# A change to a kernel

A Trainium2 kernel in Tile. Each change is traced through the code before it is run; then its result is given, and at the end why.

## The inputs

The reference program's inputs, by name, type and shape:

~~~text
x: float32 [8, 512, 256]
ctx_1024: float32 [8, 64, 256]
mask_BxSxS2_ik1: int32 [8, 512, 64]
L0_attn_W_q: float32 [256, 256]
L0_attn_W_k: float32 [256, 256]
L0_attn_W_v: float32 [256, 256]
L0_attn_W_o: float32 [256, 256]
L0_attn_W_down_kv: float32 [256, 64]
L0_attn_W_up_k: float32 [64, 256]
L0_attn_W_up_v: float32 [64, 256]
L0_ffn_W_exp: float32 [256, 1024]
L0_ffn_b_exp: float32 [1024]
L0_ffn_up_weights: float32 [10, 512, 2, 2]
L0_ffn_up_bias: float32 [1024]
L0_ffn_down_weights: float32 [10, 512, 2, 2]
L0_ffn_W_con: float32 [1024, 256]
L0_ffn_b_con: float32 [256]
L0_ffn_down_bias: float32 [256]
L1_attn_wq: float32 [1024, 256]
L1_attn_w_kv_down: float32 [128, 256]
L1_attn_w_k_up: float32 [1024, 128]
L1_attn_w_v_up: float32 [1024, 128]
L1_attn_wo: float32 [256, 1024]
L1_xattn_Wq1: float32 [256, 512]
L1_xattn_Wk1: float32 [256, 512]
L1_xattn_Wv1: float32 [256, 512]
L1_xattn_Wk2: float32 [256, 512]
L1_xattn_Wv2: float32 [256, 512]
L1_xattn_Wo: float32 [512, 256]
L1_xattn_bo: float32 [256]
L1_ffn_gamma: float32 [256]
L1_ffn_beta: float32 [256]
L1_ffn_router_w: float32 [8, 256]
L1_ffn_W1: float32 [8, 256, 1024]
L1_ffn_W2: float32 [8, 1024, 256]
~~~

## The kernel

This version passes the check below. Parts that the changes do not touch are left out, as marked.

~~~python
from contextlib import ExitStack, contextmanager
from functools import partial
import numpy as np
import concourse.bass as bass
import concourse.tile as tile
from concourse import mybir
from concourse._compat import with_exitstack
from concourse.masks import make_identity
F32 = mybir.dt.float32
I32 = mybir.dt.int32
AF = mybir.ActivationFunctionType
ALU = mybir.AluOpType
AX = mybir.AxisListType
PSUM = bass.MemoryType.PSUM
P = 128
S = 512
D = 256
S2 = 64
NT = S // P
KC = D // P
NEG = -1.0e30
LN_EPS = 1e-5
SLOT = 2048
BLK = 256
def _pipeline(units, stages, later=None, pieces=1):
    units = list(units)
    for step in range(len(units) + len(stages) - 1):
        for k, stage in enumerate(stages):
            if 0 <= step - k < len(units):
                stage(*units[step - k])
        for _ in range(pieces):
            if later:
                later.pop(0)()
    while later:
        later.pop(0)()
@with_exitstack
def decoder_kernel(ctx: ExitStack, tc: tile.TileContext, a: dict, out: bass.AP):
    nc = tc.nc
    NB = a["x"].shape[0]
    NE = a["mo_w1"].shape[0]
    REGION = NB * S
    NBLK = 2 * REGION // BLK + NE - 1
    ROW = D + NE + 1
    pe, act, dve, pool, sp = nc.tensor, nc.scalar, nc.vector, nc.gpsimd, nc.sync
    const = ctx.enter_context(tc.tile_pool(name="const", bufs=1))
    ring = ctx.enter_context(tc.tile_pool(name="ring", bufs=8))
    work = ctx.enter_context(tc.tile_pool(name="work", bufs=2))
    pp = {}
    @contextmanager
    def psum(name, s, t, o):
        with (
            tc.tile_pool(name=f"ps_s{name}", bufs=s, space=PSUM) as pp["s"],
            tc.tile_pool(name=f"ps_t{name}", bufs=t, space=PSUM) as pp["t"],
            tc.tile_pool(name=f"ps_o{name}", bufs=o, space=PSUM) as pp["o"],
        ):
            yield
    def phase(name):
        return tc.tile_pool(name=name, bufs=2, side="right", reuse_waits="tile")
    def slot(name):
        return ring.tile([P, SLOT], F32, tag="slot", name=name)
    def s_tile(name):
        return pp["s"].tile([P, 2, 512], F32, tag="s", name=name)
    def t_tile(name):
        return pp["t"].tile([P, 4, P], F32, tag="t", name=name)
    def o_tile(name):
        return pp["o"].tile([P, 512], F32, tag="o", name=name)
    n_evac = [0]
    def evac(dst, src):
        n_evac[0] += 1
        if n_evac[0] % 2:
            dve.tensor_copy(dst, src)
        else:
            act.copy(dst, src)
    ident = const.tile([P, P], F32, name="ident")
    make_identity(nc, ident)
    mhalf = const.tile([P, NT], F32, name="mhalf")
    pool.memset(mhalf, -0.5)
    one = const.tile([1, 1], F32, name="one")
    pool.memset(one, 1.0)
    row16 = const.tile([P, 4], F32, name="row16")
# ... lines 81 to 84 left out
    aug = const.tile([P, 1], F32, name="aug")
    dve.tensor_reduce(aug, row16, AX.X, ALU.add)
    noaug = const.tile([P, 1], F32, name="noaug")
    dve.tensor_scalar(noaug, aug, -1.0, 1.0, ALU.mult, ALU.add)
    xs = [const.tile([P, NT, D], F32, name=f"x{b}") for b in range(NB)]
    def load_x(b):
        sp.dma_start(out=xs[b], in_=a["x"][b].rearrange("(i p) d -> p i d", p=P))
    load_x(0)
    def rows(w):
        return w.rearrange("(c p) n -> p c n", p=P)
    w0 = slot("w0")
# ... lines 96 to 104 left out
    wo0 = const.tile([P, KC, D], F32, name="wo0")
    decay = slot("decay").rearrange("p (i n) -> p i n", i=NT)
    sp.dma_start(out=wkT, in_=rows(a["l0_wkT"]))
    sp.dma_start(out=wvT, in_=rows(a["l0_wvT"]))
    sp.dma_start(out=wdown, in_=rows(a["l0_wdown"]))
    sp.dma_start(out=wq0, in_=rows(a["l0_wq"]))
    sp.dma_start(out=wupk, in_=a["l0_wupk"])
    sp.dma_start(out=wupv, in_=a["l0_wupv"])
    sp.dma_start(out=fall, in_=a["decay"][0].partition_broadcast(P))
    sp.dma_start(out=rise, in_=a["decay"][S - 1].partition_broadcast(P))
# ... lines 115 to 117 left out
    sp.dma_start(out=decay, in_=a["decay"].rearrange("(i p) n -> p i n", p=P))
    sp.dma_start(out=wo0, in_=rows(a["l0_wo"]))
    for b in range(1, NB):
        load_x(b)
    wup = slot("wup").rearrange("p (c n) -> p c n", c=KC)
    wdnT = slot("wdnT").rearrange("p (c n) -> p c n", c=KC)
    sp.dma_start(out=wup, in_=rows(a["ff_wexp"]))
    sp.dma_start(out=wdnT, in_=rows(a["ff_wconT"]))
    upb = const.tile([P, 8], F32, name="upb")
    sp.dma_start(out=upb, in_=a["ff_upb"].rearrange("(c p) -> p c", p=P))
    dnb = const.tile([P, D], F32, name="dnb")
    dnb2 = work.tile([P, D], F32, tag="r", name="dnb2", bufs=1)
    sp.dma_start(out=dnb, in_=a["ff_bcon"].partition_broadcast(P))
    sp.dma_start(out=dnb2, in_=a["ff_dbias"].partition_broadcast(P))
    pool.tensor_tensor(dnb, dnb, dnb2, ALU.add)
    bo1 = const.tile([P, D], F32, name="bo1")
    sp.dma_start(out=bo1, in_=a["xa_bo"].partition_broadcast(P))
    ctxT = const.tile([P, KC, NB * S2], F32, name="ctxT")
    sp.dma_start(out=ctxT, in_=rows(a["ctxT"]))
    small = const.tile([P, 16], F32, name="small")
    sp.dma_start(out=small, in_=a["small"])
    hmask, rev = small[:, 0:8], small[:, 8:16]
    def transposed(dst, src, width=D):
        for c in range(width // P):
            t = t_tile("tT")
            for i in range(NT):
                pe.transpose(t[:, i, :], src[:, i, c * P : (c + 1) * P], ident)
            evac(dst[:, c, :], t.rearrange("p i n -> p (i n)"))
    def x_transposed(b):
        xT = work.tile([P, KC, S], F32, tag="xT", name="xT")
        transposed(xT, xs[b])
        return xT
    def normed(dst, r, on_act=False):
        st = work.tile([P, NT, 6], F32, tag="st", name="st")
        mv = work.tile([P, NT, 2], F32, tag="mv", name="mv")
        ve = work.tile([P, NT], F32, tag="ve", name="ve")
        rs = work.tile([P, NT], F32, tag="rs", name="rs")
# ... lines 155 to 168 left out
    def r_tile():
        return work.tile([P, NT, D], F32, tag="r", name="r", bufs=1)
# ... lines 171 to 192 left out
    def p_tile(n=S, bufs=3):
        return ph.tile([P, 2, n], F32, tag="p", name="p", bufs=bufs)
    def pt_tile():
        return ph.tile([P, 2, NT, P], F32, tag="pt", name="pt")
    def col(name, n):
        return work.tile([P, n], F32, tag=name, name=name, bufs=4)
# ... lines 199 to 219 left out
    def probs_transposed(p, pt, n):
        for j in range(2):
            t = t_tile("tP")
            for k in range(n):
                pe.transpose(t[:, k, :], p[:, j, k * P : (k + 1) * P], ident)
            evac(pt[:, j, 0:n, :], t[:, 0:n, :])
    def butterfly_ops(bfly, bias_row, ahead=4):
        def in_turn(*operands):
            tc.keep_in_program_order(pool.tensor_tensor(*operands))
        def coef(name, k, at, rows_):
            w = bfly.tile([P, 512], F32, tag="coef", name="coef", bufs=ahead + 1)
            sp.dma_start(out=w[0:rows_], in_=a[name][k, at].partition_broadcast(rows_))
            return w
        def stage(name, k, ys, cross):
# ... lines 234 to 236 left out
            for y, rows_, n in ys:
                v = y.rearrange("p c (k two s) -> p c k two s", two=2, s=stride)
                va, vb = [[v[:, c, :, j, :] for c in range(n)] for j in range(2)]
                def temp(name):
                    t = bfly.tile([P, KC, 512], F32, tag=name, name=name, bufs=1)
                    return [t[0:rows_, c].rearrange("p (k s) -> p k s", s=stride) for c in range(n)]
                def scaled_by(dst, src, w, rows_=rows_):
                    in_turn(dst, src, w[0:rows_].rearrange("p (k s) -> p k s", s=stride), ALU.mult)
# ... lines 245 to 251 left out
        def stages():
            row = bias_row.unsqueeze(1)
            for k in range(10):
                yield from stage("ff_upw", k, ((wup, P, KC), (row, 1, 1)), (1, 2))
            for k in reversed(range(10)):
                yield from stage("ff_dnw", k, ((wdnT, P, KC),), (2, 1))
# ... lines 258 to 272 left out
    def qk_tiles():
        q = ph.tile([P, S], F32, tag="q", name="q")
        k = ph.tile([P, S], F32, tag="k", name="k")
        return q, k
    def l0_prepare(b):
        def turn(c):
            if c == 0:
                live["xT", b] = work.tile([P, KC, S], F32, tag="xT", name="xT")
            t = t_tile("tT")
            for i in range(NT):
                pe.transpose(t[:, i, :], xs[b][:, i, c * P : (c + 1) * P], ident)
            act.copy(live["xT", b][:, c, :], t.rearrange("p i n -> p (i n)"))
        def latent():
            xT = live["xT", b]
            latT = work.tile([P, S], F32, tag="lat", name="lat")
            o = t_tile("o_lat").rearrange("p i n -> p (i n)")
            for k in range(KC):
                pe.matmul(o[0:64, :], lhsT=wlat[:, k, :], rhs=xT[:, k, :], start=(k == 0), stop=(k == KC - 1))
            act.copy(latT[0:64, :], o[0:64, :])
            live["lat", b] = latT
        def values():
# ... lines 294 to 308 left out
            live["att", b] = work.tile([P, NT, D], F32, tag="att", name="att")
        return [partial(turn, 0), partial(turn, 1), latent, values]
    def l0_project(b, g):
        xT, latT = live["xT", b], live["lat", b]
        q, k = qk_tiles()
        s = s_tile("s_qk")
        for c in range(KC):
            pe.matmul(s[:, 0, :], lhsT=wq0[:, c, g * P : (g + 1) * P], rhs=xT[:, c, :], start=(c == 0), stop=(c == KC - 1))
        pe.matmul(s[:, 1, :], lhsT=wupk[:, g * P : (g + 1) * P], rhs=latT[0:64, :], start=True, stop=True)
        act.copy(q, s[:, 0, :])
        act.activation(k, s[:, 1, :], AF.Identity, bias=aug)
        live["qk", b, g] = q, k
        live["mx", b, g] = col("mx", 16).rearrange("p (i j) -> p i j", i=NT)
        live["diag", b, g] = diags[g % 2]
    def l0_maxima(b, g, i):
        q, k = live["qk", b, g]
        mx = live["mx", b, g]
        for pair in range(2):
            s = s_tile("s_sc")
            for j in range(2):
                h = 32 * (2 * pair + j)
                pe.matmul(
                    s[:, j, :], lhsT=q[h : h + 32, i * P : (i + 1) * P], rhs=k[h : h + 32, :], start=True, stop=True
                )
            for j in range(2):
                h = 2 * pair + j
                dve.tensor_tensor_reduce(
                    out=scored[:, h, :],
                    in0=s[:, j, :],
                    in1=decay[:, i, :],
                    scale=1.0,
                    scalar=-3.0e38,
                    op0=ALU.mult,
                    op1=ALU.max,
                    accum_out=mx[:, i, h : h + 1],
                )
        dve.tensor_tensor(
            live["diag", b, g][:, i],
            scored[:, :, i * P : (i + 1) * P],
            mx[:, i, :].unsqueeze(2).to_broadcast([P, 4, P]),
            ALU.subtract,
        )
    def l0_shift(b, g):
        q, k = live.pop(("qk", b, g))
        mx = live.pop(("mx", b, g))
        dve.tensor_reduce(
            mneg.rearrange("p i (j r) -> p i j r", r=32)[:, :, :, 16], mx.unsqueeze(3), AX.X, ALU.max, negate=True
        )
        t = t_tile("tM")
        for i in range(NT):
            pe.transpose(t[:, i, :], mneg[:, i, :], ident)
        dve.tensor_tensor(q, q, t.rearrange("p i n -> p (i n)"), ALU.add)
        made = []
        for name, x, tab in (("kr", k, rise), ("kf", k, fall), ("qf", q, fall), ("qr", q, rise)):
            t = ph.tile([P, S], F32, tag=name, name=name)
            pool.tensor_tensor(t, x, tab, ALU.mult)
            made.append(t)
        live["st", b, g] = made
    def l0_probs(b, g, kt):
        kr, kf, qf, qr = live["st", b, g]
        diag = live["diag", b, g]
        keys = slice(kt * P, (kt + 1) * P)
        s2 = [s_tile("s_st") for _ in range(2)]
        heads = [(s2[h // 2][:, h % 2, :], h, slice(32 * h, 32 * h + 32)) for h in range(4)]
        if kt > 0:
            for s, h, r in heads:
                pe.matmul(s[:, 0 : kt * P], lhsT=kf[r, keys], rhs=qr[r, 0 : kt * P], start=True, stop=True)
        if kt < NT - 1:
            for s, h, r in heads:
                pe.matmul(s[:, (kt + 1) * P : S], lhsT=kr[r, keys], rhs=qf[r, (kt + 1) * P : S], start=True, stop=True)
        for s, h, r in heads:
            pe.transpose(s[:, keys], diag[:, kt, h, :], ident)
        pts = []
        for s in s2:
            pt = ph.tile([P, 2, S], F32, tag="pt", name="pt", bufs=3)
            act.activation(pt, s, AF.Exp, scale=1.0 / 16.0)
            pts.append(pt)
        live["pt", b, g, kt] = pts
    def l0_values(b, g, kt):
        pts = live.pop(("pt", b, g, kt))
        if kt == 0:
            live["o", b, g] = o_tile("o_pv")
        v, o = vaug[b % 2], live["o", b, g]
        for h in range(4):
            n = (4 * g + h) * 17
            pe.matmul(
                o[32 * h : 32 * h + 32, :],
                lhsT=v[:, kt, n : n + 32],
                rhs=pts[h // 2][:, h % 2, :],
                start=(kt == 0),
                stop=(kt == NT - 1),
            )
        if kt == NT - 1:
            oT = ph.tile([P, S], F32, tag="oT", name="oT", bufs=1)
            act.copy(oT, live.pop(("o", b, g)))
            live["oT", b, g] = oT
            del live["st", b, g], live["diag", b, g]
    def l0_finish(b, g):
        oT, att = live.pop(("oT", b, g)), live["att", b]
        t = t_tile("tO")
        for i in range(NT):
            pe.transpose(t[:, i, :], oT[:, i * P : (i + 1) * P], ident)
        t = t.rearrange("p i (h n) -> p i h n", n=32)
        rsum = col("rsum", 16).rearrange("p (i h) -> p i h", i=NT)
        dve.reciprocal(rsum, t[:, :, :, 16])
        dve.tensor_tensor(
            att[:, :, g * 64 : (g + 1) * 64].rearrange("p i (h n) -> p i h n", h=4),
            t[:, :, :, 0:16],
            rsum.unsqueeze(3).to_broadcast([P, NT, 4, 16]),
            ALU.mult,
        )
    def l0_output(b):
        aT = ph.tile([P, KC, S], F32, tag="aT", name="aT", bufs=1)
        r = r_tile()
        def turn(c):
            t = t_tile("tT")
            for i in range(NT):
                pe.transpose(t[:, i, :], live["att", b][:, i, c * P : (c + 1) * P], ident)
            act.copy(aT[:, c, :], t.rearrange("p i n -> p (i n)"))
        def product(i2):
            o = t_tile("o_out").rearrange("p (j i) n -> p j (i n)", j=2)
            for j in range(2):
                i = 2 * i2 + j
                for c in range(KC):
                    pe.matmul(
                        o[:, j, :], lhsT=aT[:, c, i * P : (i + 1) * P], rhs=wo0[:, c, :], start=(c == 0), stop=(c == KC - 1)
                    )
            dve.tensor_tensor(r[:, 2 * i2 : 2 * i2 + 2, :], o, xs[b][:, 2 * i2 : 2 * i2 + 2, :], ALU.add)
            if i2 == 1:
                normed(xs[b], r, on_act=True)
        return [partial(turn, 0), partial(turn, 1), partial(product, 0), partial(product, 1)]
    with tc.tile_pool(name="bfly", bufs=1, side="right") as bfly, phase("l0_self") as ph, psum("a", 3, 1, 1):
        vaug = [ph.tile([P, NT, 288], F32, name=f"vaug{n}", bufs=1) for n in range(2)]
        mneg = ph.tile([P, NT, P], F32, name="mneg", bufs=1)
        pool.memset(mneg, 0.0)
        for n in range(2):
            pool.memset(vaug[n], 1.0)
        scored = slot("scored").rearrange("p (h n) -> p h n", h=4)
        diags = [slot(f"diag{i}").rearrange("p (i h n) -> p i h n", i=NT, h=4) for i in range(2)]
        dve.tensor_tensor(wkT, wkT, wvT, ALU.add)
        o = o_tile("o_wlat")
        for c in range(KC):
            for k in range(KC):
                pe.matmul(
                    o[:, c * 64 : (c + 1) * 64],
                    lhsT=wkT[:, k, c * P : (c + 1) * P],
                    rhs=wdown[:, k, :],
                    start=(k == 0),
                    stop=(k == KC - 1),
                )
        dve.tensor_copy(wlat.rearrange("p c n -> p (c n)"), o[:, 0 : KC * 64])
        bias_row = bfly.tile([1, 1024], F32, name="bias_row")
        sp.dma_start(out=bias_row, in_=a["ff_bexp"].rearrange("(o n) -> o n", o=1))
        butterfly = butterfly_ops(bfly, bias_row)
        units = [(b, g) for b in range(NB) for g in range(4)]
        later = []
        for piece in l0_prepare(0):
            piece()
        for u in units[:2]:
            l0_project(*u)
        for u in units[:2]:
            for i in range(NT):
                l0_maxima(*u, i)
            if u == units[0]:
                l0_shift(*u)
        for n, (b, g) in enumerate(units):
            ahead2 = units[n + 2] if n + 2 < len(units) else None
            if g == 0 and b + 1 < NB:
                later.extend(l0_prepare(b + 1))
            for kt in range(NT):
                if kt == 0 and ahead2:
                    l0_project(*ahead2)
                l0_probs(b, g, kt)
                if kt:
                    if ahead2:
                        l0_maxima(*ahead2, kt)
                    l0_values(b, g, kt - 1)
                else:
                    if n:
                        l0_values(*units[n - 1], NT - 1)
                    if ahead2:
                        l0_maxima(*ahead2, kt)
                if kt == 1 and n + 1 < len(units):
                    l0_shift(*units[n + 1])
                if kt == 2 and n:
                    l0_finish(*units[n - 1])
                    if g == 0:
                        later.extend(l0_output(b - 1))
                if later:
                    later.pop(0)()
                for _ in range(3 - kt % 2):
                    next(butterfly, None)
        l0_values(*units[-1], NT - 1)
        l0_finish(*units[-1])
        later.extend(l0_output(NB - 1))
        for piece in later:
            piece()
        for _ in butterfly:
            pass
        o = o_tile("o_bias")
        for f in range(8):
            pe.matmul(o[:, f : f + 1], lhsT=bias_row[0:1, f * P : (f + 1) * P], rhs=one, start=True, stop=True)
        dve.tensor_tensor(upb, o[:, 0:8], upb, ALU.add)
    ctx.enter_context(psum("b", 2, 2, 2))
    wqT = slot("wqT").rearrange("p (c n) -> p c n", c=KC)
    wqTp = slot("wqTp").rearrange("p (c n) -> p c n", c=KC)
    kd_ku = slot("kd_ku")
    wkdT = kd_ku[:, 0:256].rearrange("p (c n) -> p c n", c=KC)
    wkuT = kd_ku[:, 256:1280]
    kp_vu = slot("kp_vu")
    wkuTp, wvuT = kp_vu[:, 0:1024], kp_vu[:, 1024:2048]
    woT1 = slot("woT1").rearrange("p (c n) -> p c n", c=8)
    tabs = slot("tabs")
    cs = tabs[:, 0:1024].rearrange("p (t n) -> p t n", t=2)
    causal = tabs[:, 1024:1536]
    sp.dma_start(out=wqT, in_=rows(a["at_wqT"]))
    sp.dma_start(out=wkdT, in_=rows(a["at_wkdT"]))
    sp.dma_start(out=wkuT, in_=a["at_wkuT"])
    sp.dma_start(out=wvuT, in_=a["at_wvuT"])
    sp.dma_start(out=cs, in_=a["rope"].rearrange("t p n -> p t n"))
    sp.dma_start(out=causal, in_=a["causal"])
    sp.dma_start(out=woT1, in_=rows(a["at_woT"]))
    def nothing(*_):
        pass
    def l0x_pre(b, i):
        if i:
            return
        xT = x_transposed(b)
        bd = ph.tile([P, KC, 8, S2], F32, tag="bd", name="bd")
        for c in range(KC):
            pool.tensor_tensor(
                bd[:, c],
                ctxT[:, c, b * S2 : (b + 1) * S2].unsqueeze(1).to_broadcast([P, 8, S2]),
                hmask.unsqueeze(2).to_broadcast([P, 8, S2]),
                ALU.mult,
            )
        mi = ph.tile([P, NT, S2], I32, tag="mi", name="mi")
        sp.dma_start(out=mi, in_=a["mask"][b].rearrange("(i p) k -> p i k", p=P))
        bias = ph.tile([P, NT, S2], F32, tag="bias", name="bias")
        dve.tensor_scalar(bias, mi, 1.0, 1.0e9, ALU.subtract, ALU.mult)
        live["xT", b], live["bd", b], live["bias", b] = xT, bd, bias
    def l0x_scores(b, i):
        xT, bd, bias = live["xT", b], live["bd", b], live["bias", b]
        s = s_tile("s_xs")
        for c in range(KC):
            pe.matmul(
                s[:, c, :],
                lhsT=xT[:, c, i * P : (i + 1) * P],
                rhs=bd[:, c].rearrange("p h k -> p (h k)"),
                start=True,
                stop=True,
            )
        p = p_tile().rearrange("p j n -> p (j n)")[:, 0:1024].rearrange("p (h k) -> p h k", h=16)
        mx, sums = col("mx16", 16), col("sums16", 16)
        dve.scalar_tensor_tensor(
            p,
            s.rearrange("p c (h k) -> p (c h) k", k=S2),
            0.25,
            bias[:, i, :].unsqueeze(1).to_broadcast([P, 16, S2]),
            ALU.mult,
            ALU.add,
        )
        dve.tensor_reduce(mx, p, AX.X, ALU.max)
        dve.tensor_tensor(p, p, mx.unsqueeze(2).to_broadcast([P, 16, S2]), ALU.subtract)
        act.activation(p, p, AF.Exp)
        dve.tensor_reduce(sums, p, AX.X, ALU.add)
        live["p", b, i] = p, sums
    def l0x_transposes(b, i):
        p, sums = live.pop(("p", b, i))
        pf = p.rearrange("p h k -> p (h k)")
        pt = pt_tile().rearrange("p j k n -> p (j k) n")
        for c in range(2):
            t = t_tile("tP")
            for h in range(4):
                pe.transpose(t[:, h, :], pf[:, (4 * c + h) * P : (4 * c + h + 1) * P], ident)
            evac(pt[:, 4 * c : 4 * c + 4, :], t)
        live["pt", b, i] = pt, sums
    def l0x_values(b, i):
        pt, sums = live.pop(("pt", b, i))
        o = o_tile("o_xpv")
        for h in range(8):
            pe.matmul(o[:, h * 32 : (h + 1) * 32], lhsT=pt[:, h, :], rhs=v2[:, b, h, :], start=True, stop=True)
        rsum = col("rsum16", 16)
        dve.reciprocal(rsum, sums)
        if i == 0:
            live["r", b] = ph.tile([P, NT, D], F32, tag="rx", name="rx", bufs=1)
        r = live["r", b]
        dve.tensor_tensor(
            r[:, i, :].rearrange("p (h n) -> p h n", h=16),
            o[:, 0:D].rearrange("p (h n) -> p h n", h=16),
            rsum.unsqueeze(2).to_broadcast([P, 16, 16]),
            ALU.mult,
        )
        pool.tensor_tensor(r[:, i, :], r[:, i, :], xs[b][:, i, :], ALU.add)
        if i == NT - 1:
            normed(xs[b], r)
            behind.extend(([nothing] if b == 0 else []) + [nothing] + ffn(b))
    behind = []
    def half_swapped(dst, src):
        d = dst.rearrange("p (h two n) -> p h two n", two=2, n=32)
        s = src.rearrange("p (h two n) -> p h two n", two=2, n=32)
        for j in range(2):
            pool.tensor_copy(d[:, :, j, :], s[:, :, 1 - j, :])
    for c in range(KC):
        half_swapped(wqTp[:, c, :], wqT[:, c, :])
    half_swapped(wkuTp, wkuT)
    def big_tile(name, bufs=1):
        return ph.tile([P, 8, S], F32, tag="big", name=name, bufs=bufs)
    def ffn(b):
        def start():
            live["xT", b] = x_transposed(b)
        def up(f2):
            xT = live["xT", b]
            s = s_tile("s_h")
            for j in range(2):
                f = 2 * f2 + j
                for c in range(KC):
                    pe.matmul(
                        s[:, j, :],
                        lhsT=wup[:, c, f * P : (f + 1) * P],
                        rhs=xT[:, c, :],
                        start=(c == 0),
                        stop=(c == KC - 1),
                    )
            g = ph.tile([P, 2, S], F32, tag="g", name="g", bufs=6)
            for j in range(2):
                f = 2 * f2 + j
                act.activation(g[:, j, :], s[:, j, :], AF.Gelu, bias=upb[:, f : f + 1])
            live["g", b, f2] = g
        def down(i2):
            if i2 == 0:
                xb = work.tile([P, NT, D], F32, tag="att", name="xb")
                pool.tensor_tensor(xb, xs[b], dnb.unsqueeze(1).to_broadcast([P, NT, D]), ALU.add)
                live["down", b] = xb, r_tile()
            xb, r = live["down", b]
            o = o_tile("o_out").rearrange("p (i n) -> p i n", i=2)
            for j in range(2):
                i = 2 * i2 + j
                for f in range(8):
                    pe.matmul(
                        o[:, j, :],
                        lhsT=live["g", b, f // 2][:, f % 2, i * P : (i + 1) * P],
                        rhs=wdn[:, f, :],
                        start=(f == 0),
                        stop=(f == 7),
                    )
            dve.tensor_tensor(r[:, 2 * i2 : 2 * i2 + 2, :], o, xb[:, 2 * i2 : 2 * i2 + 2, :], ALU.add)
            if i2 == NT // 2 - 1:
                normed(xs[b], r)
        return [start] + [partial(up, f2) for f2 in range(4)] + [partial(down, i2) for i2 in range(2)]
    with phase("l0_context_ffn") as ph:
        v2 = ph.tile([P, NB, 8, 32], F32, tag="v2", name="v2", bufs=1)
        pool.memset(v2, 0.0)
        for b in range(NB):
            for j in range(2):
                sp.dma_start(
                    out=v2[64 * j : 64 * (j + 1), b, :, 16 * j : 16 * (j + 1)],
                    in_=a["ctx"][b * S2 : (b + 1) * S2, :].rearrange("k (h two n) -> k h two n", two=2, n=16)[:, :, j, :],
                )
        wdn = ph.tile([P, 8, D], F32, tag="wdn", name="wdn", bufs=1)
        for f in range(0, 8, 2):
            t = t_tile("tW")
            for j in range(4):
                pe.transpose(t[:, j, :], wdnT[:, j % 2, (f + j // 2) * P : (f + j // 2 + 1) * P], ident)
            evac(wdn[:, f : f + 2, :].rearrange("p f n -> p (f n)"), t.rearrange("p j n -> p (j n)"))
        _pipeline(
            [(b, i) for b in range(NB) for i in range(NT)],
            [l0x_pre, l0x_scores, l0x_transposes, l0x_values],
            behind,
            pieces=2,
        )
    def big_tile(name, bufs=1):
        return ph.tile([P, 8, S], F32, tag="big", name=name, bufs=bufs)
    dram = ctx.enter_context(tc.tile_pool(name="dram", bufs=1, space=bass.MemoryType.DRAM))
    rows_in = dram.tile([NE * REGION, ROW], F32, name="rows_in")
    total = dram.tile([NB * S + P, D], F32, name="total")
    keep = ctx.enter_context(tc.tile_pool(name="routing", bufs=1))
    inumbers = keep.tile([P, NB * NT + NE], I32, name="inumbers")
    numbers = keep.tile([P, NB * NT + NE], F32, name="numbers")
    tokens_at = keep.tile([P, NB * NT + 1], F32, name="tokens_at")
    pool.iota(inumbers[:, 0 : NB * NT + 1], pattern=[[P, NB * NT + 1]], base=0, channel_multiplier=1)
    dve.tensor_copy(tokens_at, inumbers[:, 0 : NB * NT + 1])
    zero = keep.tile([P, ROW], F32, name="zero")
    pool.memset(zero, 0.0)
    dve.tensor_copy(zero[:, D + NE : D + NE + 1], tokens_at[:, NB * NT : NB * NT + 1])
    fills = rows_in.rearrange("(n r p) d -> n p r d", p=P, r=NT)
    for n in range(NE * REGION // (NT * P)):
        sp.dma_start(out=fills[n], in_=zero.unsqueeze(1).to_broadcast([P, NT, ROW]))
    def roped(dst, s):
        ab = ph.tile([P, 2, S], F32, tag="rope", name="rope")
        dve.tensor_tensor(ab, s, cs, ALU.mult)
        pool.tensor_tensor(dst, ab[:, 0, :], ab[:, 1, :], ALU.add)
    def l1_pre(b, c, i):
        if i:
            return
        if c == 0:
            xT = x_transposed(b)
            latT = work.tile([P, S], F32, tag="lat", name="lat")
            o = o_tile("o_lat")
            for k in range(KC):
                pe.matmul(o, lhsT=wkdT[:, k, :], rhs=xT[:, k, :], start=(k == 0), stop=(k == KC - 1))
            evac(latT, o)
            live["xT", b], live["lat", b] = xT, latT
        xT, latT = live["xT", b], live["lat", b]
        cols = slice(c * P, (c + 1) * P)
        q, k = qk_tiles()
        s = s_tile("s_q")
        for j, w in enumerate((wqT, wqTp)):
            for kc in range(KC):
                pe.matmul(s[:, j, :], lhsT=w[:, kc, cols], rhs=xT[:, kc, :], start=(kc == 0), stop=(kc == KC - 1))
        roped(q, s)
        s = s_tile("s_k")
        for j, w in enumerate((wkuT, wkuTp)):
            pe.matmul(s[:, j, :], lhsT=w[:, cols], rhs=latT, start=True, stop=True)
        roped(k, s)
        t = t_tile("t_v")
        for j in range(NT):
            pe.matmul(t[:, j, :], lhsT=latT[:, j * P : (j + 1) * P], rhs=wvuT[:, cols], start=True, stop=True)
        v = ph.tile([P, NT, P], F32, tag="vc", name="vc")
        act.copy(v, t)
        live["qkv", b, c] = q, k, v
    def scaled(p, sums, n):
        rsum = col("rsum", 4)
        dve.reciprocal(rsum[:, 0:2], sums[:, 0:2])
        for j in range(2):
            dve.tensor_scalar(p[:, j, 0:n], p[:, j, 0:n], rsum[:, j : j + 1], None, ALU.mult)
    put_off = []
    def l1_scores(b, c, i):
        q, k, _ = live["qkv", b, c]
        n = (i + 1) * P
        s = s_tile("s_sc")
        for j in range(2):
            h = 64 * j
            pe.matmul(
                s[:, j, 0:n], lhsT=q[h : h + 64, i * P : (i + 1) * P], rhs=k[h : h + 64, 0:n], start=True, stop=True
            )
        p = p_tile(bufs=4)
        sums = col("sums", 4)
        masked_softmax(s, p, causal[:, S - n : S], n, 1.0 / 8.0, (ALU.add, ALU.max), sums, 0)
        scaled(p, sums, n)
        live["p", b, c, i] = p
    def l1_transposes(b, c, i):
        pt = pt_tile()
        probs_transposed(live.pop(("p", b, c, i)), pt, i + 1)
        live["pt", b, c, i] = pt
    def out_tile(b, c, i):
        if i == 0:
            live["o", b, c] = o_tile("o_pv")
        return live["o", b, c][:, i * P : (i + 1) * P]
    def out_done(b, c, w, n, plus, then=None):
        if c == 0:
            live["aT", b] = big_tile("aT")
        aT = live["aT", b]
        evac(aT[:, c, :], live.pop(("o", b, c)))
        if c == n - 1:
            project_and_norm(b, aT, w, n, plus(), put_off)
            if then:
                then(b)
    def l1_values(b, c, i):
        pt = live.pop(("pt", b, c, i))
        _, _, v = live["qkv", b, c]
        o = out_tile(b, c, i)
        for k in range(i + 1):
            for j in range(2):
                pe.matmul(
                    o[64 * j : 64 * (j + 1)],
                    lhsT=v[:, k, 64 * j : 64 * (j + 1)],
                    rhs=pt[:, j, k, :],
                    start=(k == 0),
                    stop=(k == i),
                )
        if i == NT - 1:
            out_done(b, c, woT1, 8, lambda: xs[b])
    with phase("l1_self") as ph:
        _pipeline(
            [(b, c, i) for b in range(NB) for c in range(8) for i in range(NT)],
            [l1_pre, l1_scores, nothing, l1_transposes, l1_values],
            put_off,
        )
    q1_k1 = slot("q1_k1")
    v1_k2 = slot("v1_k2")
    v2_o = slot("v2_o")
    wq1 = q1_k1[:, 0:1024].rearrange("p (c n) -> p c n", c=KC)
    wk1 = q1_k1[:, 1024:2048].rearrange("p (c n) -> p c n", c=KC)
    wv1 = v1_k2[:, 0:1024].rearrange("p (c n) -> p c n", c=KC)
    wk2 = v1_k2[:, 1024:2048].rearrange("p (c n) -> p c n", c=KC)
    wv2 = v2_o[:, 0:1024].rearrange("p (c n) -> p c n", c=KC)
    wo1 = v2_o[:, 1024:2048].rearrange("p (c n) -> p c n", c=4)
    for dst, name in ((wk2, "xa_wk2"), (wv2, "xa_wv2"), (wq1, "xa_wq1"), (wk1, "xa_wk1"), (wv1, "xa_wv1"), (wo1, "xa_wo")):
        sp.dma_start(out=dst, in_=rows(a[name]))
    NC2 = NB * S2
    k2 = slot("k2").rearrange("p (c n) -> p c n", c=4)
    for c in range(4):
        o = o_tile("o_k2")
        for kc in range(KC):
            pe.matmul(
                o[:, 0:NC2],
                lhsT=wk2[:, kc, c * P : (c + 1) * P],
                rhs=ctxT[:, kc, :],
                start=(kc == 0),
                stop=(kc == KC - 1),
            )
        evac(k2[:, c, 0:NC2], o[:, 0:NC2])
    def l1x_pre(b, c, i):
        if i:
            return
        if c == 0:
            xT = x_transposed(b)
            o = o_tile("o_v2")
            for kc in range(KC):
                pe.matmul(
                    o[0:S2, :], lhsT=ctxT[:, kc, b * S2 : (b + 1) * S2], rhs=wv2[:, kc, :], start=(kc == 0), stop=(kc == KC - 1)
                )
            vx = work.tile([P, S], F32, tag="lat", name="vx")
            evac(vx[0:S2, :], o[0:S2, :])
            live["xT", b], live["vx", b] = xT, vx
        xT = live["xT", b]
        cols = slice(c * P, (c + 1) * P)
        q, k = qk_tiles()
        s = s_tile("s_qk")
        for j, w in enumerate((wq1, wk1)):
            for kc in range(KC):
                pe.matmul(s[:, j, :], lhsT=w[:, kc, cols], rhs=xT[:, kc, :], start=(kc == 0), stop=(kc == KC - 1))
        act.mul(q, s[:, 0, :], 0.125)
        dve.tensor_copy(k, s[:, 1, :])
        t = t_tile("t_v")
        for j in range(NT):
            for kc in range(KC):
                pe.matmul(
                    t[:, j, :],
                    lhsT=xT[:, kc, j * P : (j + 1) * P],
                    rhs=wv1[:, kc, cols],
                    start=(kc == 0),
                    stop=(kc == KC - 1),
                )
        v = ph.tile([P, NT, P], F32, tag="vc", name="vc")
        act.copy(v, t)
        live["qkv", b, c] = q, k, v
    def l1x_scores(b, c, i):
        q, k, _ = live["qkv", b, c]
        p = p_tile(S + S2, bufs=4)
        sums = col("sums", 4)
        nm = col("nm", 2)
        for j in range(2):
            h = 64 * j
            lhsT = q[h : h + 64, i * P : (i + 1) * P]
            s = s_tile("s_sc").rearrange("p t n -> p (t n)")
            pe.matmul(s[:, 0:S], lhsT=lhsT, rhs=k[h : h + 64, :], start=True, stop=True)
            pe.matmul(s[:, S : S + S2], lhsT=lhsT, rhs=k2[h : h + 64, c, b * S2 : (b + 1) * S2], start=True, stop=True)
            dve.tensor_reduce(nm[:, j : j + 1], s[:, 0 : S + S2], AX.X, ALU.max, negate=True)
            act.activation(
                p[:, j, :], s[:, 0 : S + S2], AF.Exp, bias=nm[:, j : j + 1], accum_out=sums[:, j : j + 1]
            )
        scaled(p, sums, S + S2)
        live["p", b, c, i] = p
    def l1x_transposes(b, c, i):
        p = live.pop(("p", b, c, i))
        pt = pt_tile()
        probs_transposed(p, pt, NT)
        t = t_tile("tP2")
        for j in range(2):
            pe.transpose(t[0:S2, j, :], p[:, j, S : S + S2], ident)
        pt2 = ph.tile([P, 2, P], F32, tag="pt2", name="pt2")
        evac(pt2[0:S2], t[0:S2, 0:2, :])
        live["pt", b, c, i] = pt, pt2
    def l1x_values(b, c, i):
# ... lines 875 to 890 left out
        def plus():
            xb = work.tile([P, NT, D], F32, tag="att", name="xb")
            pool.tensor_tensor(xb, xs[b], bo1.unsqueeze(1).to_broadcast([P, NT, D]), ALU.add)
            return xb
        if i == NT - 1:
            out_done(b, c, wo1, 4, plus, routed)
    gb = keep.tile([P, 2, KC], F32, name="gb")
    sp.dma_start(out=gb[:, 0, :], in_=a["mo_gamma"].rearrange("(c p) -> p c", p=P))
    sp.dma_start(out=gb[:, 1, :], in_=a["mo_beta"].rearrange("(c p) -> p c", p=P))
    rw = keep.tile([P, KC, NE], F32, name="rw")
    sp.dma_start(out=rw, in_=rows(a["mo_rwT"]))
    ones = keep.tile([P, P], F32, name="ones")
    under = keep.tile([P, P], F32, name="under")
# ... lines 904 to 907 left out
    steps = keep.tile([P, REGION // BLK], F32, name="steps")
    region = keep.tile([P, NE], F32, name="region")
    count = keep.tile([P, NE], F32, name="count")
# ... lines 911 to 916 left out
    def e_tile(name):
        return work.tile([P, NT, NE], F32, tag=name, name=name, bufs=1)
    def e_col(name):
        return work.tile([P, NT], F32, tag=name, name=name, bufs=1)
    def over_e(c):
        return c.unsqueeze(2).to_broadcast([P, NT, NE])
    def over_i(c):
        return c.unsqueeze(1).to_broadcast([P, NT, NE])
    def route_norm(b):
        z = keep.tile([P, NT, ROW], F32, tag="zr", name="z")
        normed(z[:, :, 0:D], xs[b])
        dve.tensor_scalar(xs[b], xs[b], 2.0, None, ALU.mult)
        sp.dma_start(out=total[b * S : (b + 1) * S, :].rearrange("(i p) d -> p i d", p=P), in_=xs[b])
        live["z", b] = z
    def route_transposes(b):
        z = live["z", b]
        xnT = work.tile([P, KC, S], F32, tag="xT", name="xnT")
# ... lines 934 to 982 left out
    def route_places(b):
# ... lines 984 to 996 left out
        for k in range(2):
            dve.tensor_tensor(hit, picks[k], rank, ALU.mult)
            dve.tensor_reduce(place, hit, AX.X, ALU.add)
            row = work.tile([P, NT], I32, tag=f"irow{k}", name="irow", bufs=2)
# ... lines 1001 to 1008 left out
    def routed(b):
        put_off.extend(partial(f, b) for f in (route_norm, route_transposes, route_picks, route_places))
# ... lines 1011 to 1017 left out
    def f_tile(name, shape):
        return ph.tile(shape, F32, name=name, bufs=1)
# ... lines 1020 to 1047 left out
    itab = ph.tile([1, 2, NBLK], I32, name="itab", bufs=1)
# ... lines 1049 to 1057 left out
    def moe_load(n):
        cells = ph.tile([1, 2], I32, tag="cells", name="cells", bufs=8)
        dve.tensor_copy(cells, itab[:, :, n])
        e = sp.value_load(cells[0:1, 0:1], min_val=0, max_val=NE - 1)
        m = sp.value_load(cells[0:1, 1:2], min_val=0, max_val=NE * REGION // BLK - 1)
        w1 = slot("we1").rearrange("p (c n) -> p c n", c=KC)
        w2 = slot("we2").rearrange("p (f n) -> p f n", f=8)
        xr = ph.tile([P, BLK // P, ROW], F32, tag="xr", name="xr", bufs=5)
        sp.dma_start(out=xr, in_=by_block[bass.ds(m, 1)].rearrange("o p i d -> p (o i) d"))
        sp.dma_start(out=w1, in_=a["mo_w1"][bass.ds(e, 1)].rearrange("o (c p) n -> p (o c) n", p=P))
        sp.dma_start(out=w2, in_=a["mo_w2"][bass.ds(e, 1)].rearrange("o (f p) n -> p (o f) n", p=P))
        live["load", n] = xr, w1, w2, cells
    def moe_pre(n):
        xr = live["load", n][0]
        xnT = ph.tile([P, KC, BLK], F32, tag="xnT", name="xnT")
# ... lines 1073 to 1084 left out
    def moe_up(n):
        _, w1, _, _ = live["load", n]
        xnT = live.pop(("xnT", n))
        h = ph.tile([P, 8, BLK], F32, tag="h", name="h")
# ... lines 1089 to 1102 left out
    def moe_down(n):
# ... lines 1104 to 1115 left out
        wt = ph.tile([P, BLK // P, NE], F32, tag="wt", name="wt", bufs=2)
        share = ph.tile([P, BLK // P], F32, tag="share", name="share", bufs=2)
        to = ph.tile([P, BLK // P], I32, tag="to", name="to", bufs=4)
# ... lines 1119 to 1125 left out
        y = ph.tile([P, BLK // P, D], F32, tag="y", name="y", bufs=3)
# ... lines 1127 to 1137 left out
    for b in range(NB):
        t = ph.tile([P, NT, D], F32, tag="last", name="last", bufs=4)
        sp.dma_start(out=t, in_=total[b * S : (b + 1) * S, :].rearrange("(i p) d -> p i d", p=P))
        y = ph.tile([P, NT, D], F32, tag="y_out", name="y_out", bufs=2)
        normed(y, t, on_act=True)
        sp.dma_start(out=out[b].rearrange("(i p) d -> p i d", p=P), in_=y)
def _shape_constants():
# ... lines 1145 to 1152 left out
    rope = np.stack([np.tile(cos.T, (2, 1)), np.tile(sin.T, (2, 1))])
    p = np.arange(P)
    causal = np.zeros((P, S), f)
    causal[:, S - P :] = np.where(p[None, :] > p[:, None], f(NEG), f(0.0))
    small = np.zeros((P, 16), f)
    small[:, 0:8] = p[:, None] // 16 == np.arange(8)[None, :]
    small[:, 8:16] = 8 - np.arange(8)
    return {"decay": decay, "rope": rope, "causal": causal, "small": small}
def _padded_heads(w):
    w = w.reshape(w.shape[0], -1, 16)
    return np.pad(w, ((0, 0), (0, 0), (0, 16))).reshape(w.shape[0], -1)
def _arrays(i):
    i = {k: np.asarray(v) for k, v in i.items()}
    ctx = i["ctx_1024"].reshape(-1, D)
    def maps(w):
        return w.transpose(0, 2, 3, 1).reshape(10, 4, 512)
    laid = {
# ... lines 1170 to 1187 left out
        "ff_dbias": i["L0_ffn_down_bias"],
        "at_wqT": i["L1_attn_wq"].T,
        "at_wkdT": i["L1_attn_w_kv_down"].T,
        "at_wkuT": i["L1_attn_w_k_up"].T,
        "at_wvuT": i["L1_attn_w_v_up"].T,
        "at_woT": i["L1_attn_wo"].T,
        "xa_wq1": i["L1_xattn_Wq1"],
        "xa_wk1": i["L1_xattn_Wk1"],
# ... lines 1196 to 1208 left out
def kernel(**inputs):
# ... lines 1210 to 1213 left out
    for name, v in _arrays(inputs).items():
        arrays[f"in_{name}"] = v
        args[name] = nc.dram_tensor(f"in_{name}", v.shape, mybir.dt.from_np(v.dtype), kind="ExternalInput").ap()
    out = nc.dram_tensor("out_0", arrays["in_x"].shape, F32, kind="ExternalOutput").ap()
# ... lines 1218 to 1222 left out
~~~

## The check

Each version is built for the chip and then run in the instruction-level simulator with its race detector on. The run must end, and the outputs must be finite and agree with the reference within bounds. A version can fail by a data race, a semaphore race, a deadlock, NaN or inf, wrong values, a read of memory that it has not written, or a refusal by the build. The simulator fills memory that was never written with NaN and refuses most reads of bytes that still belong to an earlier tile. Tile gives a tile its slot at its first write; tiles of one tag take their slots in the order in which the code first writes them, while other ready work may be reordered; a deadlock over slots is found when the kernel is built.

## Change 1, to the kernel above

~~~diff
--- before.py
+++ after.py
@@ -521,13 +521,14 @@
     tabs = slot("tabs")
     cs = tabs[:, 0:1024].rearrange("p (t n) -> p t n", t=2)
     causal = tabs[:, 1024:1536]
-    sp.dma_start(out=wqT, in_=rows(a["at_wqT"]))
-    sp.dma_start(out=wkdT, in_=rows(a["at_wkdT"]))
-    sp.dma_start(out=wkuT, in_=a["at_wkuT"])
-    sp.dma_start(out=wvuT, in_=a["at_wvuT"])
-    sp.dma_start(out=cs, in_=a["rope"].rearrange("t p n -> p t n"))
-    sp.dma_start(out=causal, in_=a["causal"])
-    sp.dma_start(out=woT1, in_=rows(a["at_woT"]))
+    def weights_of_layer_1():
+        sp.dma_start(out=wqT, in_=rows(a["at_wqT"]))
+        sp.dma_start(out=wkdT, in_=rows(a["at_wkdT"]))
+        sp.dma_start(out=wkuT, in_=a["at_wkuT"])
+        sp.dma_start(out=wvuT, in_=a["at_wvuT"])
+        sp.dma_start(out=cs, in_=a["rope"].rearrange("t p n -> p t n"))
+        sp.dma_start(out=causal, in_=a["causal"])
+        sp.dma_start(out=woT1, in_=rows(a["at_woT"]))
     def nothing(*_):
         pass
     def l0x_pre(b, i):
@@ -547,6 +548,8 @@
         bias = ph.tile([P, NT, S2], F32, tag="bias", name="bias")
         dve.tensor_scalar(bias, mi, 1.0, 1.0e9, ALU.subtract, ALU.mult)
         live["xT", b], live["bd", b], live["bias", b] = xT, bd, bias
+        if b == 1:
+            weights_of_layer_1()
     def l0x_scores(b, i):
         xT, bd, bias = live["xT", b], live["bd", b], live["bias", b]
         s = s_tile("s_xs")
~~~

### Trace

1. The diff, hunk by hunk.
 - Hunk 1 wraps seven `sp.dma_start` calls in `def weights_of_layer_1()`. Destinations are `wqT`, `wkdT` and `wkuT` (both in `kd_ku`), `wvuT` (in `kp_vu`), `cs` and `causal` (in `tabs`), and `woT1`. All are tiles of tag `slot` in pool `ring`, `bufs=8`, 8192 bytes per partition each. Sizes are unchanged.
 - Hunk 2 adds `if b == 1: weights_of_layer_1()` at the end of `l0x_pre`. There is no new tile, PSUM bank, explicit semaphore or index.

2. Where the call lands in program order. `l0x_pre` begins with `if i: return`, so the call runs only for unit `(1, 0)`. The units of `_pipeline` are `[(b, i) for b in range(NB) for i in range(NT)]`, with NT = 512 // 128 = 4.
 - Step 0: stage 0 gets `(0, 0)`, b = 0, and no load is issued.
 - Steps 1 to 3: stage 0 gets `(0, 1)` to `(0, 3)` and returns at once.
 - Step 4: stage 0 gets `(1, 0)`, and the seven loads are issued, once.
 - Later batches, if any, have b of 2 or more and add no load. The last steps feed only the later stages.
 If NB were 1, the call would never happen. The value of NB comes from `a["x"].shape[0]`, which is 8 by the input list. With NB of at least 2, the loads are traced in the fifth step of that pipeline.

3. Python scope of the moved code. `weights_of_layer_1` closes over `wqT`, `wkdT`, `wkuT`, `wvuT`, `cs`, `causal`, `woT1`, `rows`, `a` and `sp`. Each is bound before the definition, and none of the printed later lines rebinds one; `wq1`, `wk1` and `wv1` are different names. The call therefore resolves to the intended tiles. Each DMA goes from DRAM to SBUF in F32 on the SP queue with the same operands as before, so operand legality does not change.

4. Readers of the seven destinations in layer 1. `l1_pre` reads `wkdT`, `wqT`, `wqTp`, `wkuT`, `wkuTp` and `wvuT`; `roped` reads `cs`; `l1_scores` reads `causal`; `out_done` receives `woT1`. All run under `with phase("l1_self")`, traced after `with phase("l0_context_ffn")`. For NB of at least 2 the loads precede them in the trace, and Tile's dependency tracking orders these reads behind the writes. So the direct readers of `wkdT`, `wvuT`, `cs`, `causal` and `woT1` are served.

5. Readers between the old place and the new one. After the `def` of `l0x_values` stand these module-flow lines of the kernel body:
 `for c in range(KC): half_swapped(wqTp[:, c, :], wqT[:, c, :])` and `half_swapped(wkuTp, wkuT)`.
 They are not inside a function. They run as the body is traced, before `with phase("l0_context_ffn") as ph:` opens and therefore before any `l0x_pre`. `half_swapped` issues `pool.tensor_copy(d[:, :, j, :], s[:, :, 1 - j, :])` for j = 0 and 1.
 By hand:
 - c = 0, j = 0: reads the odd 32-column groups of `wqT[:, 0, :]` and writes the even groups of `wqTp[:, 0, :]`; j = 1 does the reverse.
 - c = 1 (the last, KC = 256 // 128 = 2): the same for `wqT[:, 1, :]`.
 - `wkuT`, 1024 columns: the same two copies, from columns 256 to 1279 of `kd_ku` into columns 0 to 1023 of `kp_vu`.
 That is six copies on GpSimd, each reading bytes whose only printed writer is now in `weights_of_layer_1`.

6. Question: does another line write `wqT` or `wkuT` before those copies? `wqT = slot("wqT")` only makes the tile; `kd_ku = slot("kd_ku")` likewise, and `rearrange` or slicing writes nothing. In the old code `sp.dma_start(out=wqT, ...)` and `sp.dma_start(out=wkuT, ...)` stood above the copies. Those were the sole writers and have moved below. No memset touches either tile. The left-out ranges before this place belong to earlier parts and cannot name tiles created here, apart from closures, and none of the visible closures do so. The reads precede every write of their tile.

7. Could dependency tracking repair the order by delaying the copies? Tile records read-after-write from access history in trace order. When a copy is recorded, `wqT` has no earlier write, so no such edge exists. The later DMA into `wqT` is instead recorded as a write after the copy's read, which puts the DMA behind the copy. Reordering of ready work cannot reverse that edge. The copies are thus bound to read before the load on every schedule.

8. What the copies find. A tile gets its slot at its first write, and `wqT`'s first write is the later DMA. At the copy the tile has no written bytes and properly no slot: whatever physical place is used either was never written or holds an earlier `slot` tile, since the eight-slot ring also served `w0`, `decay`, `scored` and others. Both are what the check refuses as a read of unwritten or foreign bytes. The same holds for `kd_ku` under `wkuT`.

9. Other candidate failures at this place.
 - Deadlock: a read waiting for a slot given by a write that waits for the read would be a cycle, found at build. Whether the builder stalls there or reports the unwritten read is not settled by the printed lines, and the ordering fault comes first.
 - NaN: if execution went on, `wqTp` and `wkuTp` would carry bad data into `s[:, 1, :]` in `l1_pre`, then through `roped` into `q` and `k`. That is downstream of the read.
 - Race: the copy and the later DMA on the same tile are ordered by the write-after-read edge, so no unordered pair is created.

10. Ring order of first writes. Before, `wqT`, `kd_ku`, `kp_vu` and `tabs` were first written by DMAs in turn. Now `wqTp` and `kp_vu` (through `wkuTp`) are first written by the copies, ahead of `wqT`, `kd_ku`, `tabs` and `woT1`. The slot count needed does not grow, but the source tiles are requested after the tiles computed from them, which agrees with step 8.

11. Weighing. The direct layer 1 reads close by trace order. The six GpSimd copies of `half_swapped` do not: they read `wqT` and `wkuT` before any write, on every schedule. The forecast is a failure as a read of memory not yet written; a build-time slot cycle is the less likely form of the same fault, and NaN comes only later.

Verdict before the run: it reads memory that it has not written, or goes out of bounds (chance of passing: 3 in 100).

### Result

The version failed with a data race.

~~~text
RaceCondition: Single-core race (core 0)
WRITE(scored_153) without proper synchronization with prior op READ(wqT_6437) which is Pool instruction #437, but this WRITE is only synchronized with Pool instructions through #424.
Prior Instruction I-6443 :  PL TensorCopy wait:S[PE_49]>=2664 out=[dt.float32@wqTp_6438_set:[[2048, 128], [64, 16], [1, 32]]] in=[dt.float32@wqT_6437_set+32:[[2048, 128], [64, 16], [1, 32]]] 
Current Instruction I-5989 : DVE TENSOR_TENSOR_REDUCE_MULT_MAX wait:S[PE_49]>=2678 out=[dt.float32@scored_153_set:[[2048, 128], [1, 512]], dt.float32@mx_5965_set:[[16, 128], [1, 1]]] in=[dt.float32@s_sc_5986_set:[[1024, 128], [1, 512]], dt.float32@decay_94_set:[[2048, 128], [1, 512]], -300000000000000000000000000000000000000, 1] isa_opcode=174 verify=True op_name=TENSOR_TENSOR_REDUCE_MULT_MAX rd1_en=True subdim=0 shape=CustomDveShape.TTSS imm2=0.0 row=1 perf_max=0 stateful=False 
~~~

## Trying a fix

Step 5 of the trace found it: `READ(wqT_6437)`, Pool instruction #437, I-6443, is a `half_swapped` copy that precedes its load. The DVE write of `scored_153`, I-5989, synchronized only through Pool #424, meets that unanchored read. The copies must follow the moved loads.

~~~diff
--- before.py
+++ after.py
@@ -530,4 +530,7 @@
         sp.dma_start(out=causal, in_=a["causal"])
         sp.dma_start(out=woT1, in_=rows(a["at_woT"]))
+        for c in range(KC):
+            half_swapped(wqTp[:, c, :], wqT[:, c, :])
+        half_swapped(wkuTp, wkuT)
     def nothing(*_):
         pass
@@ -613,7 +616,4 @@
         for j in range(2):
             pool.tensor_copy(d[:, :, j, :], s[:, :, 1 - j, :])
-    for c in range(KC):
-        half_swapped(wqTp[:, c, :], wqT[:, c, :])
-    half_swapped(wkuTp, wkuT)
     def big_tile(name, bufs=1):
         return ph.tile([P, 8, S], F32, tag="big", name=name, bufs=bufs)
~~~

Both source tiles are now written before the six copies read them, and first writes of the ring return to the order of the passing kernel. The six layer 1 tiles with `wup` and `wdnT` make eight, the ring's count. The remaining risk is a slot cycle through the Pool queue, which does not look likely. Chance of passing: 91 in 100.

The patched version passed the check.

The run confirms that loads followed by copies pass, with `wqT` and `wkuT` mended together; neither copy group was tested alone, and the patched version was not run on a chip. The patch cures the fault and keeps the deferred loads. It gives up the copies' early place: they now stand on the Pool queue in the pipeline's fifth step. The pass does not test the forecast's case of an NB of 1.

## Why change 1 failed

Tile gives a slot at the tile's first write, and that write carries the wait for the slot's earlier tenant. Before the change the copies were ordered after the loads, and so behind that tenant's last use. Without the earlier load they had neither order. How `wqT` came by its address is not printed.

A chip would be harmed (not run): the copies precede their loads in program order, so `wqTp` holds foreign data, and `l1_pre` uses it.

The trace in hindsight. Steps 5 to 7 found the misplaced read correctly, and step 8 even named `scored` among the ring's tenants. Step 9 went wrong: "no unordered pair is created". It tested only the copy against the later DMA into the same tile and assumed that the earlier tenant of the bytes was ordered too.

`l0_maxima` writes `scored` anew for every unit, which supplies the other side of the pair. Since other ready work may be reordered, the copy could move into that loop.

Step 8 allowed that the place read might hold an earlier `slot` tile, and the message bears that out; what failed is its claim that the check would refuse the read, and with it the forecast of step 11, since a race was reported instead. The slot cycle raised in step 9 did not appear, for the build finished.

To carry over. When tile loads are moved into a function called later, list every reader left between the old and new place, and check such a reader against the slot's earlier tenant too, since the wait for that tenant goes with the tile's first write.
